# A change to a kernel

A Trainium2 kernel in raw Bass. Each change is traced through the code before it is run; then its result is given, and at the end why.

## The inputs

From the reference program:

~~~python
kernel_name = 'mk_gnn_resnorm_d1_gnn_r32_a82b99'
~~~

The reference program's inputs, by name, type and shape:

~~~text
x: float32 [3125, 128]
src: int32 [50000]
dst: int32 [50000]
edge_type_5: int32 [50000]
L0_gnn_W_Q: float32 [5, 8, 128, 16]
L0_gnn_W_K: float32 [5, 8, 128, 16]
L0_gnn_W_V: float32 [5, 8, 128, 16]
L0_gnn_attn_bias: float32 [5, 8]
L0_gnn_out_proj_w: float32 [128, 128]
L0_gnn_out_proj_b: float32 [128]
L0_gnn_ln_gamma: float32 [128]
L0_gnn_ln_beta: float32 [128]
~~~

## The kernel

This version passes the check below. Parts that the changes do not touch are left out, as marked.

~~~python
from contextlib import ExitStack
import concourse.bass as bass
from concourse import mybir
F32 = mybir.dt.float32
BF16 = mybir.dt.bfloat16
I32 = mybir.dt.int32
ALU = mybir.AluOpType
ACT = mybir.ActivationFunctionType
AX_X = mybir.AxisListType.X
P = 128
BIG = 1.0e30
def gnn_layer(nc, x, src, dst, etype, w_q, w_k, w_v, attn_bias, out_w, out_b, gamma, beta, out):
    N, HID = x.shape
    E = src.shape[0]
    R, H, _, D = w_q.shape
    RH = R * H
    TILES = -(-N // P)
    NPAD = TILES * P
    LASTN = N - (TILES - 1) * P
    ROWS = -(-E // P)
# ... lines 21 to 23 left out
    STEPS = -(-(ROWS + TILES - 1) // (2 * B)) * 2 * B
    NB = STEPS // B
    NI = NB // 2
    ROWT = -(-STEPS // P)
    RROWS = ROWS + 1
    KW = HID + H
# ... lines 30 to 38 stand in the diff
    DLOC_DONE = ADDR_DONE + 7
    SHIFT_DONE = DLOC_DONE + 3
    CHK_P = max(p for p in range(1, P + 1) if E % p == 0)
# ... lines 42 to 48 stand in the diff
    v_tab = nc.dram_tensor("v_table", [NPAD * R, HID], F32).ap()
    q_tab = nc.dram_tensor("q_table", [NPAD * R, HID], F32).ap()
    dflat = nc.dram_tensor("local_dst", [1, ROWT * P * P + 2], F32).ap()
    pen_rows = nc.dram_tensor("run_penalty", [1, ROWT * P * P], F32).ap()
    with ExitStack() as ctx:
        def sb(name, shape, dt=F32):
            return ctx.enter_context(nc.sbuf_tensor(name, shape, dt))
        def sem(name):
            return ctx.enter_context(nc.semaphore(name))
# ... lines 58 to 63 stand in the diff
        iota_i = sb("iota_i", [P, P], I32)
        ident = sb("ident", [P, P])
        ones = sb("ones", [P, P])
        step_id = sb("step_id", [P, ROWT])
        step_i = sb("step_i", [P, ROWT], I32)
        crow_i = sb("crow_i", [1, RROWS], I32)
# ... lines 70 to 86 stand in the diff
        cplus = sb("cplus", [1, RROWS])
        row_f = sb("row_f", [P, ROWT])
        row_i = sb("row_i", [P, ROWT], I32)
        tile_f = sb("tile_f", [P, ROWT])
        addr2 = sb("addr2", [P, ROWT, 2])
        addr_row = sb("addr_row", [1, 2, ROWT * P], I32)
        rel_row = sb("rel_row", [1, STEPS], I32)
# ... lines 94 to 110 left out
        erf = flat_p[:, 0:6 * ROWT * P].rearrange("p (n k e) -> p n k e", n=6, k=ROWT)
# ... lines 112 to 123 left out
        dst_f, lo_f, hi_f, before, rank, spot_f = (flat_l[:, 5 * TILES + n:5 * TILES + n + 1] for n in range(6))
# ... lines 125 to 144 left out
        att = sb("att", [P, 2, B, H])
        node_max = sb("node_max", [P, (TILES + B - 1) * RH])
        node_sum = sb("node_sum", [P, (TILES + B - 1) * RH])
        node3 = sb("node3", [P, TILES * R, 3, H], BF16)
        agg = logit[:].rearrange("p s h -> p (s h)")[:, 0:TILES * HID].rearrange("p (t c) -> p t c", t=TILES)
        hh = prob[:].rearrange("p s h -> p (s h)")[:, 0:TILES * HID].rearrange("p (t c) -> p t c", t=TILES)
        sq = work[:, 0:TILES * HID].rearrange("p (t c) -> p t c", t=TILES)
        agt = sb("agt", [P, 2, P])
# ... lines 153 to 163 stand in the diff
            "nden_rdy split d_oh d_ohtp d_oht d_ex d_sel "
            "vist_ready v0 v1 v2 v3 wv_ready v_mm agg_rdy "
            "o_tr o_cp o_mm o_ev fin s_out sq_ask sq_got pool_turn act_turn sp_turn pe_turn dve_turn").split()}
        CREDIT = 4
        def upto(b):
            return b + CREDIT + 1
        x_full = x[0:(TILES - 1) * P, :].rearrange("(t p) d -> p t d", p=P)
        out_full = out[0:(TILES - 1) * P, :].rearrange("(t p) d -> p t d", p=P)
        block = ctx.enter_context(nc.Block())
        def pairs(engine, first, end, batch):
            with engine.Fori(first // 2, end // 2) as i:
                for j in range(2):
                    batch(2 * i + j, j)
        def end_slot(b):
            return (2, 0, 1, 3)[b % 4]
        def fours(engine, batch):
            with engine.Fori(0, (LAG - 2) // 4) as i:
                for q in range(4):
                    batch(4 * i + q + NB - LAG, q)
        def short_of(engine):
            return engine.value_load(long_i[0:1, 1:2], min_val=0, max_val=1)
        def long_of(engine):
# ... lines 186 to 191 stand in the diff
            sp.dma_start(chk[CHK_P - 1:CHK_P, CHK_C:CHK_C + 1], dst[E - 1:E].rearrange("(p c) -> p c", p=1)).then_inc(s["s_chk"], 16)
            sp.wait_ge(s["s_pad"], 2)
            for n, a in enumerate((src, dst, etype)):
                sp.dma_start(rec[0:FULL, n * P:(n + 1) * P], a[0:FULL * P].rearrange("(c e) -> c e", e=P)).then_inc(s["s_rec"], 16)
                sp.dma_start(rec[FULL:FULL + 1, n * P:n * P + TAIL], a[FULL * P:E].rearrange("(c e) -> c e", c=1)).then_inc(s["s_rec"], 16)
                sp.dma_start(rec[FULL:FULL + 1, n * P + TAIL:(n + 1) * P], pad_row[:, n * P + TAIL:(n + 1) * P]).then_inc(s["s_rec"], 16)
            sp.dma_start(rec[ROWS:RROWS, :], pad_row[:, :]).then_inc(s["s_rec"], 16)
            sp.wait_ge(s["s_rec"], 160)
            sp.wait_ge(s["flag_rdy"], 1)
            with sp.If(sp.value_load(unsorted_i[0:1, 0:1], min_val=0, max_val=1) > 0):
                with sp.Fori(0, ROWS) as n:
                    sp.wait_ge(s["sort_add"], n + 1)
                    sp.sem_inc(s["sp_turn"], 1)
                    sp.dma_start(edge3, rec[bass.ds(n, 1), :].rearrange("c (a e) -> e (c a)", a=3), allow_slow_non_contiguous=True).then_inc(s["sort_in"], 16)
                sp.wait_ge(s["sort_add"], ROWS + 1)
                with sp.Fori(0, ROWS) as n:
                    sp.wait_ge(s["sort_placed"], n + 1)
                    sp.sem_inc(s["sp_turn"], 1)
                    sp.dma_start(edge3, rec[bass.ds(n, 1), :].rearrange("c (a e) -> e (c a)", a=3), allow_slow_non_contiguous=True).then_inc(s["sort_in"], 16)
                sp.wait_ge(s["sort_placed"], ROWS + 1)
                sp.dma_start(rec[0:ROWS, :], srt).then_inc(s["sort_back"], 16)
# ... lines 213 to 218 stand in the diff
            sp.dma_start(dflat[:, ROWT * P * P + 1:ROWT * P * P + 2], neg5[:, 1:2]).then_inc(s["s_dfl"], 16)
# ... lines 220 to 262 stand in the diff
            sp.wait_ge(s["s_out"], 32)
        @block.gpsimd
        def _(pool):
            nc.gpsimd.memset(pad_row[:, 0:3 * P], 0).then_inc(s["s_ip"], 1)
            pool.wait_ge(s["s_ip"], 1)
            nc.gpsimd.memset(pad_row[:, P:2 * P], NPAD - 1).then_inc(s["s_pad"], 1)
            nc.gpsimd.memset(neg5[:], -5.0e5).then_inc(s["s_pad"], 1)
            nc.gpsimd.iota(iota_i[:], [[1, P]], base=0, channel_multiplier=0).then_inc(s["s_const"], 1)
            nc.gpsimd.iota(crow_i[:], [[1, RROWS]], base=0, channel_multiplier=0).then_inc(s["s_const"], 1)
            nc.gpsimd.iota(step_i[:], [[P, ROWT]], base=0, channel_multiplier=1).then_inc(s["s_const"], 1)
            nc.gpsimd.memset(zeros[:], 0.0)
            nc.gpsimd.memset(ones[:], 1.0).then_inc(s["s_const"], 1)
            nc.gpsimd.memset(ident[:], 0.0).then_inc(s["s_id"], 1)
            pool.wait_ge(s["s_id"], 1)
            nc.gpsimd.affine_select(out=ident[:], in_=ident[:], compare_op=ALU.not_equal, fill=1.0, base=0,
                                    pattern=[[-1, P]], channel_multiplier=1).then_inc(s["s_id"], 1)
            pool.wait_ge(s["flag_rdy"], 1)
            with pool.If(pool.value_load(unsorted_i[0:1, 0:1], min_val=0, max_val=1) > 0):
                pool.sem_inc(s["sort_placed"], 1)
# ... lines 282 to 285 left out
                with pool.Fori(0, ROWS) as n:
                    pool.wait_ge(s["sort_spot"], n + 1)
                    pool.sem_inc(s["pool_turn"], 1)
                    for a in range(3):
                        nc.gpsimd.indirect_dma_start(srt.rearrange("c (w o) -> (c w) o", o=1), bass.IndirectOffsetOnAxis(ap=spot[:, a:a + 1], axis=0),
                                                     edge3[:, a:a + 1], None).then_inc(s["sort_out"], 16)
                    pool.wait_ge(s["sort_out"], 48 * n + 48)
                    pool.sem_inc(s["sort_placed"], 1)
            pool.wait_ge(s["in_order"], 1)
            pool.wait_ge(s["sch"], ROWI_DONE)
# ... lines 296 to 303 stand in the diff
                    pool.wait_ge(s["ist_ready"], upto(b))
                    pool.sem_inc(s["pool_turn"], 1)
                    done = s["kq0"] if j == 0 else s["kq1"]
# ... lines 307 to 312 stand in the diff
                    pool.sem_inc(s["pool_turn"], 1)
                    for k in range(B):
                        nc.gpsimd.indirect_dma_start(vg[:, q, k, :], None, v_tab,
                                                     bass.IndirectOffsetOnAxis(ap=ist[:, q // 2, q % 2, k:k + 1], axis=0)).then_inc(s[f"v{q}"], 16)
        @block.scalar
# ... lines 318 to 348 stand in the diff
                nc.scalar.copy(ist[:, j, 1, :], qidx[:, bass.ds(B * b, B)]).then_inc(s["ist_ready"], 1)
            stage_indices(0, 0)
            stage_indices(1, 1)
            def logits_batch(b, j):
                act.wait_ge(s["logit_done"], upto(b))
                act.sem_inc(s["act_turn"], 1)
                stage_indices(b + 2, j)
            def last_edges(b, j):
                act.wait_ge(s["tmax_mm"], upto(b - 2))
                act.wait_ge(s["fb_ready"], upto(b))
                act.sem_inc(s["act_turn"], 1)
                for k in range(B):
                    last = nc.scalar.activation(fe[:, j, k, :], back_ps[:, (j * B + k) * RH:(j * B + k + 1) * RH], ACT.Copy,
                                                scale=islast[:, bass.ds(B * b + k, 1)])
                last.then_inc(s["fe_ready"], 1)
            def one_hot_back(b, j):
                act.wait_ge(s["c_ex"], upto(b - 2))
                act.wait_ge(s["c_ohtp"], upto(b))
                nc.scalar.copy(oht[:, j, :, :].rearrange("p b n -> p (b n)"), turn_ps[j]).then_inc(s["c_oht"], 1)
            def exponential(b, j):
# ... lines 369 to 374 stand in the diff
                one_hot_back(b - LAG + 1, 1 - j)
                last_edges(b, j)
            def logits_only(b, j):
                logits_batch(b, j)
                last_edges(b, j)
# ... lines 380 to 386 stand in the diff
                pairs(act, LAG, NB, both_batches)
            with act.If(long_of(act) > 0):
                pairs(act, LAG, NB, logits_only)
                one_hot_back(0, 0)
                pairs(act, 0, NB - LAG, softmax_only)
# ... lines 392 to 394 left out
            def stage_value_indices(b, q):
                nc.scalar.copy(ist[:, q // 2, q % 2, :], kidx[:, bass.ds(B * b, B)]).then_inc(s["vist_ready"], 1)
            for q in range(2):
                stage_value_indices(q, q)
            with act.Fori(0, NB // 4) as i:
                for q in range(4):
                    b = 4 * i + q
                    act.wait_ge(s["wv_ready"], upto(b - 2))
                    act.sem_inc(s["act_turn"], 1)
# ... lines 404 to 406 left out
                    nc.scalar.copy(oht_v[:, q % 2, :, :].rearrange("p b n -> p (b n)"), bank[7]).then_inc(s["d_oht"], 1)
            for t in range(TILES):
# ... lines 409 to 411 left out
                nc.scalar.copy(agt[:, t % 2, :], bank[t % 2][:, 0:P]).then_inc(s["o_cp"], 1)
# ... lines 413 to 416 left out
        def _(pe):
            mm = nc.tensor.matmul
            for name in ("mlt_ready", "fb_ready", "tmax_mm", "c_ohtp", "c_ex", "c_den", "d_ohtp", "d_ex", "v_mm"):
                pe.sem_inc(s[name], CREDIT)
            def addrs_of(which, b):
                return nc.values_load_multi_w_load_instructions(
                    addr_row[0:1, which, bass.ds(B * b, B)], engines=[mybir.EngineType.PE], min_val=0,
                    max_val=(TILES - 1) * (P if which else RH), skip_runtime_bounds_check_because="tiles are clamped to TILES - 1 when the schedule is made")[1]
            def window_addrs_of(b):
                return nc.values_load_multi_w_load_instructions(
# ... lines 427 to 434 stand in the diff
            pe.wait_ge(s["flag_rdy"], 1)
            with pe.If(pe.value_load(unsorted_i[0:1, 0:1], min_val=0, max_val=1) > 0):
                with pe.Fori(0, ROWS) as n:
                    pe.wait_ge(s["sort_oh"], n + 1)
                    pe.sem_inc(s["pe_turn"], 1)
                    mm(bank[1][:, 0:TILES], oh_lo, oh_hi, start=True, stop=True).then_inc(s["sort_cnt"], 1)
# ... lines 441 to 443 left out
                mm(bank[2][:, 0:TILES], above, count, start=False, stop=True).then_inc(s["sort_start"], 1)
                with pe.Fori(0, ROWS) as n:
                    pe.wait_ge(s["sort_oh"], n + ROWS + 1)
                    pe.sem_inc(s["pe_turn"], 1)
                    mm(bank[1][:, 0:TILES], oh_lo, oh_hi, start=True, stop=True).then_inc(s["sort_cnt"], 1)
                    nc.tensor.transpose(bank[3][:, 0:P], oh_lo, ident[:])
                    nc.tensor.transpose(bank[3][:, P:2 * P], dst_rep, ident[:]).then_inc(s["sort_t"], 1)
                    pe.wait_ge(s["sort_tc"], n + 1)
                    pe.sem_inc(s["pe_turn"], 1)
# ... lines 453 to 495 stand in the diff
                pe.wait_ge(s["ml_ready"], upto(b))
                pe.sem_inc(s["pe_turn"], 1)
                for k in range(B):
                    last = nc.tensor.transpose(ml_ps[j][0:RH, k * P:(k + 1) * P], ml[:, j, k, :, :].rearrange("p r h -> p (r h)"), ident[:])
                last.then_inc(s["mlt_ready"], 1)
            def maxima_back(b, j):
                pe.wait_ge(s["fe_ready"], upto(b - 2))
                pe.wait_ge(s["f_ready"], upto(b))
                pe.sem_inc(s["pe_turn"], 1)
                for k in range(B):
                    last = nc.tensor.transpose(back_ps[:, (j * B + k) * RH:(j * B + k + 1) * RH], fwd[:, j, k * P:(k + 1) * P], ident[0:RH, 0:RH])
                last.then_inc(s["fb_ready"], 1)
            def to_nodes(window, at, one_hot, values, done):
                mm(window, zeros[0:1, 0:P], zeros[0:1, :], start=True, stop=True)
                for k in range(B):
                    last = mm(window[:, bass.ds(at[k], RH)], one_hot[:, k, :], values[:, k, :],
                              start=False, stop=True, skip_group_check=True)
                last.then_inc(done, 1)
            def maxima_to_nodes(b, j):
                at = window_addrs_of(b)
                pe.wait_ge(s["oh_ready"], upto(b))
                pe.wait_ge(s["t_acc"], upto(b))
                pe.wait_ge(s["fe_ready"], upto(b))
                pe.sem_inc(s["pe_turn"], 1)
                to_nodes(win_t, at, oh[:, j, :, :], fe[:, j, :, :], s["tmax_mm"])
            def sums_to_nodes(b, j, slot):
# ... lines 522 to 524 left out
                pe.sem_inc(s["pe_turn"], 1)
                to_nodes(win_d, at, oh[:, slot, :, :], pm[:, j, :, :, :].rearrange("p b r h -> p b (r h)"), s["c_den"])
            def turn_c(b, j, slot):
                pe.wait_ge(s["c_oht"], upto(b - 2))
                pe.wait_ge(s["c_oh"], upto(b))
                for k in range(B):
                    last = nc.tensor.transpose(turn_ps[j][:, k * P:(k + 1) * P], oh[:, slot, k, :], ident[:])
                last.then_inc(s["c_ohtp"], 1)
            def expand_c(b, j, maxima):
# ... lines 534 to 537 left out
                pe.sem_inc(s["pe_turn"], 1)
                for k in range(B):
                    last = mm(exp_ps[:, k * RH:(k + 1) * RH], oht[:, j, k, :], node_max[:, bass.ds(at[k], RH)], start=True, stop=True)
                last.then_inc(s["c_ex"], 1)
            def both_batches(b, j, first=False):
                masked_logits(b, j)
                if not first:
                    sums_to_nodes(b - LAG - 1, 1 - j, 3 - j)
                maxima_to_nodes(b - 1, 1 - j)
# ... lines 547 to 556 stand in the diff
                    sums_to_nodes(b - 1, 1 - j, 3 - j)
# ... lines 558 to 565 stand in the diff
                expand_c(0, 0, LAG - 3)
                both_batches(LAG, 0, True)
                both_batches(LAG + 1, 1)
                pairs(pe, LAG + 2, NB, both_batches)
                maxima_to_nodes(NB - 1, 1)
            with pe.If(long_of(pe) > 0):
                pairs(pe, LAG, NB, logits_only)
                maxima_to_nodes(NB - 1, 1)
# ... lines 574 to 587 left out
            def turn_and_expand_d(b, q):
                pe.wait_ge(s["d_sel"], upto(b - 1))
                pe.wait_ge(s["d_oh"], upto(b))
                for k in range(B):
                    last = nc.tensor.transpose(bank[7][:, k * P:(k + 1) * P], oh[:, q, k, :], ident[:])
                last.then_inc(s["d_ohtp"], 1)
                at = addrs_of(0, b)
                pe.wait_ge(s["d_oht"], upto(b))
                pe.sem_inc(s["pe_turn"], 1)
                for k in range(B):
                    last = mm(bank[7][:, 3 * k * RH:3 * (k + 1) * RH], oht_v[:, q % 2, k, :],
                              node3[:].rearrange("p g n h -> p (g n h)")[:, bass.ds(at[k] * 3, 3 * RH)], start=True, stop=True)
                last.then_inc(s["d_ex"], 1)
            def aggregate(b, q):
                at = addrs_of(1, b)
                pe.wait_ge(s["wv_ready"], upto(b))
                pe.sem_inc(s["pe_turn"], 1)
                for k in range(B):
                    last = mm(agg_ps[:, bass.ds(at[k], HID)], oh[:, q, k, :], prod[:, q % 2, k, :],
                              start=False, stop=True, skip_group_check=True)
                last.then_inc(s["v_mm"], 1)
# ... lines 609 to 617 left out
            def project(t):
# ... lines 619 to 621 left out
                mm(bank[2 + t % 2][:, 0:HID], agt[:, t % 2, :], wo_t[:], start=True, stop=True).then_inc(s["o_mm"], 1)
            pe.wait_ge(s["agg_rdy"], 1)
            for t in range(TILES):
                if t >= 2:
                    pe.wait_ge(s["o_cp"], t - 1)
                nc.tensor.transpose(bank[t % 2][:, 0:P], agg[:, t, :], ident[:]).then_inc(s["o_tr"], 1)
# ... lines 628 to 631 left out
        def _(dve):
            V = nc.vector
            for name in ("logit_done", "ml_ready", "oh_ready", "f_ready", "t_acc", "d_acc", "c_oh", "c_sel", "c_z", "c_pm", "d_oh", "d_sel", "wv_ready"):
                dve.sem_inc(s[name], CREDIT)
# ... lines 636 to 648 left out
            dve.wait_ge(s["s_const"], 4)
            dve.wait_ge(s["flag_rdy"], 1)
            with dve.If(dve.value_load(unsorted_i[0:1, 0:1], min_val=0, max_val=1) > 0):
# ... lines 652 to 664 left out
                dve.sem_inc(s["sort_add"], 1)
                with dve.Fori(0, ROWS) as n:
# ... lines 667 to 669 left out
                    dve.sem_inc(s["sort_oh"], 1)
# ... lines 671 to 678 left out
                dve.sem_inc(s["sort_base"], 1)
# ... lines 680 to 683 left out
                with dve.Fori(0, ROWS) as n:
                    c = Chain("sort_dve", PLACE * n + SPLIT * ROWS)
                    split_edge(c, n + ROWS)
                    V.tensor_scalar(dst_rep, ones[:], dst_f, None, ALU.mult).then_inc(s["sort_oh"], 1)
# ... lines 688 to 704 left out
                    dve.sem_inc(s["sort_spot"], 1)
                    V.tensor_tensor(start, start, bank[1][:, 0:TILES], ALU.add).then_inc(s["sort_add"], 1)
            sch = Chain("sch")
            dve.wait_ge(s["s_lastd"], 16)
# ... lines 709 to 715 left out
            for k in range(ROWT):
                V.tensor_scalar(less[:, k, :], bank[0][:, 0:RROWS], step_id[:, k:k + 1], None, ALU.is_lt).then_inc(s["dve_turn"], 1)
            dve.wait_ge(s["dve_turn"], ROWT)
# ... lines 719 to 721 left out
            assert sch.n == ROWI_DONE
            sch.link(V.tensor_tensor(tile_f[:], step_id[:], row_f[:], ALU.subtract))
            sch.link(V.tensor_scalar(tile_f[:], tile_f[:], float(TILES - 1), None, ALU.min))
            sch.link(V.tensor_scalar(addr2[:, :, 0], tile_f[:], float(RH), None, ALU.mult))
            sch.link(V.tensor_scalar(addr2[:, :, 1], tile_f[:], float(P), None, ALU.mult))
# ... lines 727 to 733 stand in the diff
            V.memset(acc_row[:, 0:1], 0).then_inc(s["addr_rdy"], 1)
            V.tensor_copy(acc_row[:, 1:NB + 1], by_batch[:, :, 0]).then_inc(s["addr_rdy"], 1)
            V.tensor_tensor(spans[:], addr_row[:, 0, 0:STEPS - SPAN - 1], addr_row[:, 0, SPAN + 1:STEPS], ALU.is_equal).then_inc(s["addr_rdy"], 1)
            dve.wait_ge(s["addr_rdy"], 6)
            V.tensor_reduce(fell[0:1, :], spans[:], AX_X, ALU.max).then_inc(s["addr_rdy"], 1)
            dve.wait_ge(s["addr_rdy"], 7)
# ... lines 740 to 746 left out
            sch.link(V.tensor_tensor(erf[:, 1, :, :], erf[:, 1, :, :], esf[:, :, 2, :], ALU.add))
            sch.link(V.tensor_copy(erf[:, 2, :, :], esf[:, :, 2, :]))
            sch.link(V.tensor_tensor(erf[:, 3, :, :], esf[:, :, 1, :], addr2[:, :, 1:2].broadcast_to((P, ROWT, P)), ALU.subtract))
            assert sch.n == DLOC_DONE
            dve.wait_ge(s["s_shl"], 32)
            sch.link(V.tensor_tensor(erf[:, 4, :, :], erf[:, 3, :, :], shl[:, 1, :, :], ALU.not_equal))
            sch.link(V.tensor_tensor(erf[:, 5, :, :], erf[:, 3, :, :], shl[:, 0, :, :], ALU.not_equal))
            sch.link(V.tensor_scalar(erf[:, 5, :, :], erf[:, 5, :, :], -BIG, None, ALU.mult))
# ... lines 755 to 791 stand in the diff
                    last = V.tensor_scalar(oh[:, slot, k, :], iota_n[:], dloc[:, bass.ds(B * b + k, 1)], None, ALU.is_equal)
                last.then_inc(done, 1)
            def per_type(t, b):
                return t[:, bass.ds(B * b, B), :].unsqueeze(3).broadcast_to((P, B, R, H))
            PER_B = 2
            def logits_batch(b, j):
# ... lines 798 to 801 left out
                V.tensor_tensor(logit[:, bass.ds(B * b, B), :], lsum[:, j, :, :], kg[:, j, :, HID:KW], ALU.add).then_inc(s["logit_done"], 1)
# ... lines 803 to 808 left out
            def scan(b, j):
                dve.wait_ge(s["f_ready"], upto(b - 1))
# ... lines 811 to 813 left out
                V.tensor_tensor_scan(fwd[:, j, :], pen_s[:, j, :], ml_ps[j][0:RH, :], fwd[:, 1 - j, B * P - 1:B * P],
                                     ALU.add, ALU.max).then_inc(s["f_ready"], 1)
            def take_window(b, nodes, window, summed, taken):
                at = dve.value_load(acc_row[0:1, bass.ds(b, 1)], min_val=0, max_val=(TILES - 1) * RH)
                dve.wait_ge(taken, upto(b - 1))
                dve.sem_inc(s["dve_turn"], 1)
                dve.wait_ge(summed, upto(b - 1))
                dve.sem_inc(s["dve_turn"], 1)
                V.tensor_tensor(nodes[:, bass.ds(at, WIN)], nodes[:, bass.ds(at, WIN)], window, ALU.add).then_inc(taken, 1)
            def pick_type(c, b, sel, src_bank, parts, tsel, expanded, taken):
# ... lines 824 to 827 left out
                dve.sem_inc(taken, 1)
# ... lines 829 to 836 left out
            def exponentials_by_type(b, j):
                dve.wait_ge(s["c_den"], upto(b - 2))
                dve.wait_ge(s["c_p"], upto(b))
                V.tensor_tensor(pm[:, j, :, :, :], prob[:, bass.ds(B * b, B), :].unsqueeze(2).broadcast_to((P, B, R, H)),
                                per_type(tmask, b), ALU.mult).then_inc(s["c_pm"], 1)
# ... lines 842 to 856 left out
            def logits_only(b, j):
                logits_batch(b, j)
                scan(b, j)
                take_max(b)
            def softmax_only(b, j):
                shifted_logits(b, j)
                next_one_hots(b, j)
# ... lines 864 to 869 stand in the diff
                pairs(dve, LAG, NB, both_batches)
                take_max(NB)
            with dve.If(long_of(dve) > 0):
                pairs(dve, LAG, NB, logits_only)
                take_max(NB)
                one_hots(0, 2, s["c_oh"])
                pairs(dve, 0, NB - LAG, softmax_only)
# ... lines 877 to 898 left out
            V.memset(psum[:, 0:7 * 512], 0.0).then_inc(s["nden_rdy"], 1)
            PER_D = 5
            def value_batch(b, j, slot, ahead, landed):
# ... lines 902 to 908 left out
                V.tensor_tensor(prod[:, j, :, :].rearrange("p b (h d) -> p (b h) d", h=H), vg[:, slot, :, :].rearrange("p b (h d) -> p (b h) d", h=H),
                                att[:, j, :, :].rearrange("p b h -> p (b h)").unsqueeze(2).broadcast_to((P, B * H, D)), ALU.mult).then_inc(s["wv_ready"], 1)
# ... lines 911 to 922 left out
            dve.wait_ge(s["s_x"], 32)
            dve.wait_ge(s["s_vecs"], 48)
# ... lines 925 to 933 left out
            def centre_and_scale(n):
# ... lines 935 to 940 left out
                dve.sem_inc(s["sq_ask"], 1)
# ... lines 942 to 967 left out
~~~

## The check

Each version is built for the chip and then run in the instruction-level simulator with its race detector on. The run must end, and the outputs must be finite and agree with the reference within bounds. A version can fail by a data race, a semaphore race, a deadlock, NaN or inf, wrong values, a read of memory that it has not written, or a refusal by the build. The simulator fills memory that was never written with NaN and refuses most reads of bytes that still belong to an earlier tile.

## Change 1, to the kernel above

~~~diff
--- before.py
+++ after.py
@@ -30,9 +30,8 @@
     LAG = 26
     SPAN = B * (LAG - 3) - (B - 1)
     WIN = B * RH
-    SCALE = 1.0 / (D ** 0.5)
-    DVE_R = list(range(0, R, 2))
-    ACT_R = list(range(1, R, 2))
+    HALF = 1.0 / D ** 0.25
+    EARLY1, EARLY2, EARLY3 = 4, 6, 8
     CPLUS_DONE = 3
     ROWI_DONE = CPLUS_DONE + 5
     ADDR_DONE = ROWI_DONE + 4
@@ -42,7 +41,7 @@
     CHK_C = E // CHK_P
     assert CHK_C + 10 <= ROWT * 3 * P
     assert HID == P and H * D == P and 0 < TAIL < P and B * P == 512
-    assert LAG % 4 == 2 and NB % 2 == 0 and SPAN + 1 < STEPS
+    assert LAG == TILES + 1 and LAG % 4 == 2 and NB % 2 == 0 and SPAN + 1 < STEPS
     rec = nc.dram_tensor("edge_rows", [RROWS, 3 * P], I32).ap()
     srt = nc.dram_tensor("sorted_edge_rows", [ROWS, 3 * P], I32).ap()
     k_tab = nc.dram_tensor("k_table", [NPAD * R, KW], F32).ap()
@@ -58,6 +57,7 @@
         psum = ctx.enter_context(nc.psum_tensor("psum", [P, 8 * 512], F32))
         bank = [psum[:, 512 * n:512 * (n + 1)] for n in range(8)]
         ml_ps, back_ps, win_t = (bank[0], bank[1]), bank[2], bank[3][:, 0:WIN]
+        v_ps = [psum[:, 512 * n:512 * n + R * HID] for n in (4, 6)]
         turn_ps, exp_ps, win_d = (bank[4], bank[5]), bank[6], bank[7][:, 0:WIN]
         agg_ps = psum[:, 0:TILES * HID]
         iota_n = sb("iota_n", [P, P])
@@ -70,17 +70,18 @@
         pad_row = sb("pad_row", [1, 3 * P], I32)
         neg5 = sb("neg5", [1, 2])
         x_n = sb("x_n", [P, TILES, HID])
+        xt_all = x_n
         xs = sb("xs", [P, 2, HID])
         xt = sb("xt", [P, 2, P])
-        w_all = sb("w_all", [P, R, 3, HID])
+        w_kq = sb("w_kq", [P, R, 2, HID])
+        w_val = sb("w_val", [P, R, HID])
         wo_raw = sb("wo_raw", [P, HID])
         wo_t = sb("wo_t", [P, HID])
         ob_all = sb("ob_all", [P, HID])
         ga_all = sb("ga_all", [P, HID])
         be_all = sb("be_all", [P, HID])
-        kst = sb("kst", [P, 2, R, KW])
-        vst = sb("vst", [P, 2, R, HID])
-        qst = sb("qst", [P, 2, R, HID])
+        kqst = sb("kqst", [P, 2, R, 2, KW])
+        vst = sb("vst", [P, 2, R * HID])
         last_i = sb("last_i", [1, RROWS], I32)
         tile_i = sb("tile_i", [1, RROWS], I32)
         crow = sb("crow", [1, RROWS])
@@ -153,11 +154,11 @@
         mu = sb("mu", [P, TILES])
         var = sb("var", [P, TILES])
         s = {n: sem(n) for n in (
-            "s_x s_xs0 s_xs1 s_w s_wo s_vecs s_bias s_pad s_ip s_rec s_lastd s_const s_id s_wot "
+            "s_x s_xs0 s_xs1 s_w s_wv s_wo s_vecs s_bias s_pad s_ip s_rec s_lastd s_const s_id s_wot "
             "s_chk chk_done fell_ps flag_rdy in_order sort_mask sort_in sort_dve sort_oh sort_zero sort_cnt sort_add sort_base sort_start "
             "sort_t sort_tc sort_rk sort_spot sort_out sort_placed sort_back "
             "sch sch_ps s_erow s_dfl s_shl s_prow pen0 pen1 addr_ps addr_rdy tr_ps tr_sb edges_rdy zero_rdy "
-            "xt_ps xt_sb tab_mm tab_dve tab_act tab_out0 tab_out1 "
+            "xt_ps xt_sb tab_mm tab_act tab_out0 tab_out1 v_in v_mul v_out vst0 vst1 x_room "
             "ist_ready kq0 kq1 logit_done ml_ready oh_ready mlt_ready f_ready fb_ready fe_ready tmax_mm "
             "long_rdy t_acc d_acc win_zero dve_b dve_c dve_d dve_v dve_t "
             "c_oh c_ohtp c_oht c_ex c_sel c_z c_p c_pm c_den "
@@ -186,6 +187,25 @@
             return engine.value_load(long_i[0:1, 0:1], min_val=0, max_val=1)
         @block.sync
         def _(sp):
+            def load_tile(t, j):
+                sp.dma_start(xs[:, j, :], x[bass.ds(t * P, P), :]).then_inc(s["s_xs0"] if j == 0 else s["s_xs1"], 16)
+            def store_tile(t, j):
+                done = s["tab_out0"] if j == 0 else s["tab_out1"]
+                sp.wait_ge(s["tab_act"], R * (t + 1))
+                sp.sem_inc(s["sp_turn"], 1)
+                sp.dma_start(k_tab[bass.ds(t * (P * R), P * R), :].rearrange("(p r) c -> p r c", r=R), kqst[:, j, :, 0, :]).then_inc(done, 16)
+                sp.dma_start(q_tab[bass.ds(t * (P * R), P * R), :].rearrange("(p r) c -> p r c", r=R), kqst[:, j, :, 1, 0:HID]).then_inc(done, 16)
+            def next_tile(t, j):
+                sp.wait_ge(s["xt_ps"], t + 1)
+                sp.sem_inc(s["sp_turn"], 1)
+                load_tile(t + 2, j)
+                store_tile(t, j)
+            def early(first, end):
+                with sp.Fori(first // 2, end // 2) as i:
+                    for j in range(2):
+                        next_tile(2 * i + j, j)
+            load_tile(0, 0)
+            load_tile(1, 1)
             sp.dma_start(chk[:, 0:CHK_C], dst.rearrange("(p c) -> p c", p=CHK_P)).then_inc(s["s_chk"], 16)
             sp.dma_start(chk[0:CHK_P - 1, CHK_C:CHK_C + 1], dst[CHK_C:E].rearrange("(p c) -> p c", c=CHK_C)[:, 0:1],
                          allow_slow_non_contiguous=True).then_inc(s["s_chk"], 16)
@@ -213,6 +233,8 @@
                 sp.wait_ge(s["sort_back"], 16)
             sp.sem_inc(s["in_order"], 1)
             sp.dma_start(last_i[:], rec.rearrange("c e -> e c")[2 * P - 1:2 * P, :], allow_slow_non_contiguous=True).then_inc(s["s_lastd"], 16)
+            sp.wait_ge(s["s_bias"], 32 * R)
+            early(0, EARLY1)
             sp.wait_ge(s["sch"], DLOC_DONE)
             sp.dma_start(dflat[:, 1:ROWT * P * P + 1].rearrange("o (k p e) -> (o p) k e", k=ROWT, e=P), erf[:, 3, :, :]).then_inc(s["s_dfl"], 16)
             sp.dma_start(dflat[:, 0:1], neg5[:, 0:1]).then_inc(s["s_dfl"], 16)
@@ -220,43 +242,41 @@
             sp.wait_ge(s["s_dfl"], 48)
             sp.dma_start(shl[:, 0, :, :], dflat[:, 0:ROWT * P * P].rearrange("o (k p e) -> (o p) k e", k=ROWT, e=P)).then_inc(s["s_shl"], 16)
             sp.dma_start(shl[:, 1, :, :], dflat[:, 2:ROWT * P * P + 2].rearrange("o (k p e) -> (o p) k e", k=ROWT, e=P)).then_inc(s["s_shl"], 16)
+            early(EARLY1, EARLY2)
             sp.wait_ge(s["sch"], SHIFT_DONE)
             sp.dma_start(pen_rows.rearrange("o (k p e) -> (o p) k e", k=ROWT, e=P), erf[:, 5, :, :]).then_inc(s["s_prow"], 16)
-            def load_tile(t, j):
-                sp.dma_start(xs[:, j, :], x[bass.ds(t * P, P), :]).then_inc(s["s_xs0"] if j == 0 else s["s_xs1"], 16)
-            def store_tile(t, j):
-                done = s["tab_out0"] if j == 0 else s["tab_out1"]
-                sp.wait_ge(s["tab_dve"], len(DVE_R) * (t + 1))
-                sp.sem_inc(s["sp_turn"], 1)
-                sp.wait_ge(s["tab_act"], len(ACT_R) * (t + 1))
-                sp.sem_inc(s["sp_turn"], 1)
-                sp.dma_start(k_tab[bass.ds(t * (P * R), P * R), :].rearrange("(p r) c -> p r c", r=R), kst[:, j, :, :]).then_inc(done, 16)
-                sp.dma_start(v_tab[bass.ds(t * (P * R), P * R), :].rearrange("(p r) c -> p r c", r=R), vst[:, j, :, :]).then_inc(done, 16)
-                sp.dma_start(q_tab[bass.ds(t * (P * R), P * R), :].rearrange("(p r) c -> p r c", r=R), qst[:, j, :, :]).then_inc(done, 16)
-            load_tile(0, 0)
-            load_tile(1, 1)
-            with sp.Fori(0, TILES // 2 - 1) as i:
+            early(EARLY2, EARLY3)
+            with sp.Fori(EARLY3 // 2, TILES // 2 - 1) as i:
                 for j in range(2):
-                    sp.wait_ge(s["xt_ps"], 2 * i + j + 1)
-                    sp.sem_inc(s["sp_turn"], 1)
-                    load_tile(2 * i + j + 2, j)
-                    store_tile(2 * i + j, j)
+                    next_tile(2 * i + j, j)
             sp.wait_ge(s["xt_ps"], TILES - 2)
             sp.dma_start(xs[0:LASTN, 0, :], x[(TILES - 1) * P:N, :]).then_inc(s["s_xs0"], 16)
             for t in range(TILES - 3, TILES):
                 store_tile(t, t % 2)
-            sp.dma_start(x_n[:, 0:TILES - 1, :], x_full).then_inc(s["s_x"], 16)
-            sp.dma_start(x_n[0:LASTN, TILES - 1, :], x[(TILES - 1) * P:N, :]).then_inc(s["s_x"], 16)
             def load_penalty(b, j):
                 sp.dma_start(pen_s[:, j, :], pen_rows[:, bass.ds(B * P * b, B * P)].broadcast_to((RH, B * P))).then_inc(s["pen0"] if j == 0 else s["pen1"], 16)
             sp.wait_ge(s["s_prow"], 16)
             load_penalty(0, 0)
             load_penalty(1, 1)
-            with sp.Fori(0, NI - 1) as i:
-                for j in range(2):
-                    sp.wait_ge(s["f_ready"], upto(2 * i + j))
-                    sp.sem_inc(s["sp_turn"], 1)
-                    load_penalty(2 * i + j + 2, j)
+            def next_penalty(b, j):
+                sp.wait_ge(s["f_ready"], upto(b))
+                sp.sem_inc(s["sp_turn"], 1)
+                load_penalty(b + 2, j)
+            def store_values(t, j):
+                sp.wait_ge(s["v_out"], t + 1)
+                sp.sem_inc(s["sp_turn"], 1)
+                sp.dma_start(v_tab[bass.ds(t * (P * R), P * R), :].rearrange("(p r) c -> p r c", r=R),
+                             vst[:, j, :].rearrange("p (r c) -> p r c", r=R)).then_inc(s["vst0"] if j == 0 else s["vst1"], 16)
+            def penalty_and_values(b, j):
+                next_penalty(b, j)
+                store_values(b - 1, 1 - j)
+            next_penalty(0, 0)
+            penalty_and_values(1, 1)
+            pairs(sp, 2, LAG, penalty_and_values)
+            pairs(sp, LAG, NB - 2, next_penalty)
+            sp.wait_ge(s["x_room"], 1)
+            sp.dma_start(x_n[:, 0:TILES - 1, :], x_full).then_inc(s["s_x"], 16)
+            sp.dma_start(x_n[0:LASTN, TILES - 1, :], x[(TILES - 1) * P:N, :]).then_inc(s["s_x"], 16)
             sp.wait_ge(s["fin"], 1)
             sp.dma_start(out_full, sq[:, 0:TILES - 1, :]).then_inc(s["s_out"], 16)
             sp.dma_start(out[(TILES - 1) * P:N, :], sq[0:LASTN, TILES - 1, :]).then_inc(s["s_out"], 16)
@@ -296,8 +316,8 @@
             for k in range(ROWT):
                 nc.gpsimd.indirect_dma_start(erow[:, k, :, :].rearrange("p a e -> p (a e)"), None, rec,
                                              bass.IndirectOffsetOnAxis(ap=row_i[:, k:k + 1], axis=0)).then_inc(s["s_erow"], 16)
-            pool.wait_ge(s["tab_out0"], 48 * (TILES - TILES // 2))
-            pool.wait_ge(s["tab_out1"], 48 * (TILES // 2))
+            pool.wait_ge(s["tab_out0"], 32 * (TILES - TILES // 2))
+            pool.wait_ge(s["tab_out1"], 32 * (TILES // 2))
             with pool.Fori(0, NI) as i:
                 for j in range(2):
                     b = 2 * i + j
@@ -307,6 +327,8 @@
                     for k in range(B):
                         nc.gpsimd.indirect_dma_start(kg[:, j, k, :], None, k_tab, bass.IndirectOffsetOnAxis(ap=ist[:, j, 0, k:k + 1], axis=0)).then_inc(done, 16)
                         nc.gpsimd.indirect_dma_start(qg[:, j, k, :], None, q_tab, bass.IndirectOffsetOnAxis(ap=ist[:, j, 1, k:k + 1], axis=0)).then_inc(done, 16)
+            pool.wait_ge(s["vst0"], 16 * (TILES - TILES // 2))
+            pool.wait_ge(s["vst1"], 16 * (TILES // 2))
             with pool.Fori(0, NB // 4) as i:
                 for q in range(4):
                     pool.wait_ge(s["vist_ready"], upto(4 * i + q))
@@ -318,31 +340,37 @@
         def _(act):
             for name in ("ist_ready", "fe_ready", "c_oht", "c_p", "d_oht", "vist_ready"):
                 act.sem_inc(s[name], CREDIT)
+            for r in range(R):
+                for n, w in ((0, w_k), (1, w_q)):
+                    act.dma_start(w_kq[:, r, n, :].rearrange("k (h d) -> k h d", h=H), w[r].rearrange("h k d -> k h d")).then_inc(s["s_w"], 16)
             for j in range(2):
                 for r in range(R):
-                    act.dma_start(kst[:, j, r, HID:KW], attn_bias[r:r + 1, :].broadcast_to((P, H))).then_inc(s["s_bias"], 16)
-            for n, w in ((0, w_k), (1, w_v), (2, w_q)):
-                for r in range(R):
-                    act.dma_start(w_all[:, r, n, :].rearrange("k (h d) -> k h d", h=H), w[r].rearrange("h k d -> k h d")).then_inc(s["s_w"], 16)
+                    act.dma_start(kqst[:, j, r, 0, HID:KW], attn_bias[r:r + 1, :].broadcast_to((P, H))).then_inc(s["s_bias"], 16)
+            for r in range(R):
+                act.dma_start(w_val[:, r, :].rearrange("k (h d) -> k h d", h=H), w_v[r].rearrange("h k d -> k h d")).then_inc(s["s_wv"], 16)
             act.dma_start(wo_raw[:], out_w).then_inc(s["s_wo"], 16)
             for t, v in ((ob_all, out_b), (ga_all, gamma), (be_all, beta)):
                 act.dma_start(t[:], v.rearrange("(a c) -> a c", a=1).broadcast_to((P, HID))).then_inc(s["s_vecs"], 16)
-            def table_tile(t, j, free):
+            def transposed_in(t, j):
                 act.wait_ge(s["xt_ps"], t + 1)
-                nc.scalar.copy(xt[:, j, :], bank[5 + j][:, 0:P]).then_inc(s["xt_sb"], 1)
+                act.sem_inc(s["act_turn"], 1)
+                nc.scalar.copy(xt_all[:, bass.ds(t, 1), :].rearrange("p o c -> p (o c)"), bank[2][:, 0:P])
+                nc.scalar.copy(xt[:, j, :], bank[2][:, 0:P]).then_inc(s["xt_sb"], 1)
+            def tables_out(t, j, free):
                 if free is not None:
                     act.wait_ge(*free)
-                for r in ACT_R:
+                for r in range(R):
                     act.wait_ge(s["tab_mm"], R * t + r + 1)
-                    nc.scalar.copy(kst[:, j, r, 0:HID], bank[r][:, 0:HID])
-                    nc.scalar.copy(vst[:, j, r, :], bank[r][:, HID:2 * HID])
-                    nc.scalar.mul(qst[:, j, r, :], bank[r][:, 2 * HID:3 * HID], SCALE).then_inc(s["tab_act"], 1)
+                    nc.scalar.mul(kqst[:, j, r, :, 0:HID], bank[3 + r][:, 0:2 * HID].rearrange("p (a c) -> p a c", a=2), HALF).then_inc(s["tab_act"], 1)
+            transposed_in(0, 0)
             for t in range(2):
-                table_tile(t, t, None)
+                transposed_in(t + 1, 1 - t)
+                tables_out(t, t, None)
             with act.Fori(1, TILES // 2) as i:
                 for j in range(2):
-                    table_tile(2 * i + j, j, (s["tab_out0"] if j == 0 else s["tab_out1"], 48 * i))
-            table_tile(TILES - 1, 0, (s["tab_out0"], 48 * (TILES // 2)))
+                    transposed_in(2 * i + j + 1, 1 - j)
+                    tables_out(2 * i + j, j, (s["tab_out0"] if j == 0 else s["tab_out1"], 32 * i))
+            tables_out(TILES - 1, 0, (s["tab_out0"], 32 * (TILES // 2)))
             act.wait_ge(s["edges_rdy"], 1)
             def stage_indices(b, j):
                 nc.scalar.copy(ist[:, j, 0, :], kidx[:, bass.ds(B * b, B)])
@@ -369,6 +397,18 @@
                 act.wait_ge(s["c_z"], upto(b))
                 act.sem_inc(s["act_turn"], 1)
                 nc.scalar.activation(prob[:, bass.ds(B * b, B), :], zed[:, j, :, :], ACT.Exp).then_inc(s["c_p"], 1)
+            def value_in(t, j):
+                nc.scalar.copy(xt[:, j, :], xt_all[:, bass.ds(t, 1), :].rearrange("p o c -> p (o c)")).then_inc(s["v_in"], 1)
+            def value_out(t, j, free):
+                if free is not None:
+                    act.wait_ge(*free)
+                    act.sem_inc(s["act_turn"], 1)
+                act.wait_ge(s["v_mul"], t + 1)
+                nc.scalar.copy(vst[:, j, :], v_ps[j]).then_inc(s["v_out"], 1)
+            def logits_and_values(b, j, first=False):
+                logits_only(b, j)
+                value_out(b - 1, 1 - j, None if first else (s["vst1"] if j == 0 else s["vst0"], 8 * (b - 2 + j)))
+                value_in(b, j)
             def both_batches(b, j):
                 logits_batch(b, j)
                 exponential(b - LAG, j)
@@ -380,7 +420,18 @@
             def softmax_only(b, j):
                 one_hot_back(b + 1, 1 - j)
                 exponential(b, j)
-            pairs(act, 0, LAG, logits_only)
+            act.wait_ge(s["xt_sb"], TILES)
+            logits_only(0, 0)
+            value_in(0, 0)
+            logits_and_values(1, 1, True)
+            logits_and_values(2, 0, True)
+            logits_and_values(3, 1)
+            with act.Fori(2, LAG // 2 - 1) as i:
+                for j in range(2):
+                    logits_and_values(2 * i + j, j)
+            logits_and_values(LAG - 2, 0)
+            logits_only(LAG - 1, 1)
+            value_out(TILES - 1, 0, (s["vst0"], 16 * ((TILES - 1) // 2)))
             act.wait_ge(s["long_rdy"], 1)
             with act.If(short_of(act) > 0):
                 one_hot_back(0, 0)
@@ -427,8 +478,6 @@
                     rel_row[0:1, bass.ds(B * b, B)], engines=[mybir.EngineType.PE], min_val=0, max_val=WIN - RH,
                     skip_runtime_bounds_check_because="a step is at most one node tile on from the step before")[1]
             pe.wait_ge(s["s_id"], 2)
-            pe.wait_ge(s["s_wo"], 16)
-            nc.tensor.transpose(bank[7][:, 0:P], wo_raw[:], ident[:]).then_inc(s["s_wot"], 1)
             pe.wait_ge(s["s_const"], 4)
             pe.wait_ge(s["chk_done"], 2)
             mm(bank[0][0:1, 0:1], fell[0:CHK_P, :], ones[0:CHK_P, 0:1], start=True, stop=True).then_inc(s["fell_ps"], 1)
@@ -453,43 +502,52 @@
                     mm(bank[2][:, 0:TILES], oh_lo_t, start, start=True, stop=True).then_inc(s["sort_rk"], 1)
             pe.wait_ge(s["sch"], CPLUS_DONE)
             mm(bank[0][:, 0:RROWS], ones[0:1, :], cplus[:], start=True, stop=True).then_inc(s["sch_ps"], 1)
+            def transpose_tile(t, j, loads):
+                pe.wait_ge(s["s_xs0"] if j == 0 else s["s_xs1"], loads)
+                nc.tensor.transpose(bank[2][:, 0:P], xs[:, j, :], ident[:]).then_inc(s["xt_ps"], 1)
+            def multiply_tile(t, j, first=False):
+                for r in range(R):
+                    if not first:
+                        pe.wait_ge(s["tab_act"], R * t - R + r + 1)
+                    mm(bank[3 + r][:, 0:2 * HID], xt[:, j, :], w_kq[:, r, :, :].rearrange("k a c -> k (a c)"),
+                       start=True, stop=True).then_inc(s["tab_mm"], 1)
+            def table_tile(t, j, loads, first=False):
+                pe.wait_ge(s["xt_sb"], t + 1)
+                transpose_tile(t + 1, 1 - j, loads)
+                multiply_tile(t, j, first)
+            def early(first, end):
+                with pe.Fori(first // 2, end // 2) as i:
+                    for j in range(2):
+                        table_tile(2 * i + j, j, 16 * (i + 1 + j))
+            transpose_tile(0, 0, 16)
+            pe.wait_ge(s["s_w"], 32 * R)
+            table_tile(0, 0, 16, True)
+            table_tile(1, 1, 32)
+            early(2, EARLY1)
             pe.wait_ge(s["sch"], ADDR_DONE)
             for n in range(2):
                 for k in range(ROWT):
-                    last = mm(bank[1 + n][0:1, k * P:(k + 1) * P], addr2[:, k, n:n + 1], ident[:], start=True, stop=True)
+                    last = mm(bank[1 - n][0:1, k * P:(k + 1) * P], addr2[:, k, n:n + 1], ident[:], start=True, stop=True)
             last.then_inc(s["addr_ps"], 1)
             for n in range(5):
                 if n == 0:
+                    early(EARLY1, EARLY2)
                     pe.wait_ge(s["sch"], DLOC_DONE)
                 if n == 4:
+                    early(EARLY2, EARLY3)
                     pe.wait_ge(s["sch"], SHIFT_DONE)
                 if n >= 2:
                     pe.wait_ge(s["tr_sb"], n - 1)
                 for k in range(ROWT):
-                    last = nc.tensor.transpose(bank[3 + n % 2][:, k * P:(k + 1) * P], erf[:, n, k, :], ident[:])
+                    last = nc.tensor.transpose(bank[n % 2][:, k * P:(k + 1) * P], erf[:, n, k, :], ident[:])
                 last.then_inc(s["tr_ps"], 1)
-            pe.wait_ge(s["s_w"], 48 * R)
-            pe.wait_ge(s["edges_rdy"], 1)
-            def table_tile(t, j, loads, first):
-                pe.wait_ge(s["s_xs0"] if j == 0 else s["s_xs1"], loads)
-                if not first:
-                    pe.wait_ge(s["xt_sb"], t)
-                nc.tensor.transpose(bank[5 + j][:, 0:P], xs[:, j, :], ident[:]).then_inc(s["xt_ps"], 1)
-                pe.wait_ge(s["xt_sb"], t + 1)
-                for r in range(R):
-                    if not first:
-                        if r in DVE_R:
-                            pe.wait_ge(s["tab_dve"], len(DVE_R) * t - len(DVE_R) + DVE_R.index(r) + 1)
-                        else:
-                            pe.wait_ge(s["tab_act"], len(ACT_R) * t - len(ACT_R) + ACT_R.index(r) + 1)
-                    mm(bank[r][:, 0:3 * HID], xt[:, j, :], w_all[:, r, :, :].rearrange("k a c -> k (a c)"),
-                       start=True, stop=True).then_inc(s["tab_mm"], 1)
-            for t in range(2):
-                table_tile(t, t, 16, t == 0)
-            with pe.Fori(1, TILES // 2) as i:
-                for j in range(2):
-                    table_tile(2 * i + j, j, 16 * i + 16, False)
-            table_tile(TILES - 1, 0, 16 * (TILES // 2 + 1), False)
+            early(EARLY3, TILES - 1)
+            pe.wait_ge(s["xt_sb"], TILES)
+            multiply_tile(TILES - 1, 0)
+            pe.wait_ge(s["s_wo"], 16)
+            pe.wait_ge(s["tr_sb"], 5)
+            nc.tensor.transpose(bank[0][:, 0:P], wo_raw[:], ident[:]).then_inc(s["s_wot"], 1)
+            pe.wait_ge(s["s_wv"], 16 * R)
             pe.wait_ge(s["zero_rdy"], 1)
             def masked_logits(b, j):
                 pe.wait_ge(s["f_ready"], upto(b - 2))
@@ -547,10 +605,23 @@
                 turn_c(b - LAG + 1, 1 - j, 3 - j)
                 maxima_back(b, j)
                 expand_c(b - LAG + 1, 1 - j, b - 2)
+            def multiply_values(t, j, first):
+                if not first:
+                    pe.wait_ge(s["v_out"], t - 1)
+                    pe.sem_inc(s["pe_turn"], 1)
+                pe.wait_ge(s["v_in"], t + 1)
+                mm(v_ps[j][:, 0:512], xt[:, j, :], w_flat[:, 0:512], start=True, stop=True)
+                mm(v_ps[j][:, 512:R * HID], xt[:, j, :], w_flat[:, 512:R * HID], start=True, stop=True).then_inc(s["v_mul"], 1)
+            w_flat = w_val[:].rearrange("p r c -> p (r c)")
             def logits_only(b, j, first=False):
                 masked_logits(b, j)
                 if not first:
                     maxima_to_nodes(b - 1, 1 - j)
+                maxima_back(b, j)
+            def logits_and_values(b, j, first=False):
+                masked_logits(b, j)
+                maxima_to_nodes(b - 1, 1 - j)
+                multiply_values(b - 1, 1 - j, first)
                 maxima_back(b, j)
             def softmax_only(b, j, first=False):
                 if not first:
@@ -558,8 +629,11 @@
                 turn_c(b + 1, 1 - j, 3 - j)
                 expand_c(b + 1, 1 - j, NB - 1)
             logits_only(0, 0, True)
-            logits_only(1, 1)
-            pairs(pe, 2, LAG, logits_only)
+            logits_and_values(1, 1, True)
+            logits_and_values(2, 0, True)
+            logits_and_values(3, 1)
+            pairs(pe, 4, LAG, logits_and_values)
+            pe.wait_ge(s["v_out"], TILES)
             pe.wait_ge(s["long_rdy"], 1)
             with pe.If(short_of(pe) > 0):
                 turn_c(0, 0, 2)
@@ -727,7 +801,7 @@
             assert sch.n == ADDR_DONE
             dve.wait_ge(s["addr_ps"], 1)
             V.tensor_copy(addr_row[:, 0, :], bank[1][0:1, :]).then_inc(s["addr_rdy"], 1)
-            V.tensor_copy(addr_row[:, 1, :], bank[2][0:1, :]).then_inc(s["addr_rdy"], 1)
+            V.tensor_copy(addr_row[:, 1, :], bank[0][0:1, :]).then_inc(s["addr_rdy"], 1)
             dve.wait_ge(s["addr_rdy"], 2)
             by_batch = addr_row[:, 0, 0:STEPS].rearrange("o (b k) -> o b k", k=B)
             V.tensor_tensor(rel_row[:].rearrange("o (b k) -> o b k", k=B), by_batch, by_batch[:, :, 0:1].broadcast_to((1, NB, B)), ALU.subtract).then_inc(s["addr_rdy"], 1)
@@ -755,37 +829,20 @@
             assert sch.n == SHIFT_DONE
             for n, t in enumerate((kidx, qidx, ety, dloc, islast)):
                 dve.wait_ge(s["tr_ps"], n + 1)
-                V.tensor_copy(t[:], bank[3 + n % 2]).then_inc(s["tr_sb"], 1)
+                V.tensor_copy(t[:], bank[n % 2]).then_inc(s["tr_sb"], 1)
             dve.wait_ge(s["tr_sb"], 5)
             for r in range(R):
                 V.tensor_scalar(tmask[:, :, r], ety[:, 0:STEPS], float(r), None, ALU.is_equal).then_inc(s["dve_turn"], 1)
             dve.wait_ge(s["dve_turn"], ROWT + R)
             V.tensor_scalar(tpen[:], tmask[:], 1.0, BIG, ALU.subtract, ALU.mult).then_inc(s["edges_rdy"], 1)
             dve.wait_ge(s["s_wot"], 1)
-            V.tensor_copy(wo_t[:], bank[7][:, 0:P]).then_inc(s["dve_turn"], 1)
+            V.tensor_copy(wo_t[:], bank[0][:, 0:P]).then_inc(s["dve_turn"], 1)
             V.memset(fwd[:, 1, B * P - 1:B * P], -BIG).then_inc(s["dve_turn"], 1)
-            V.memset(x_n[:, TILES - 1, :], 0.0).then_inc(s["dve_turn"], 1)
-            dve.wait_ge(s["s_bias"], 32 * R)
-            def table_tile(t, j, free):
-                if free is not None:
-                    dve.wait_ge(*free)
-                for r in DVE_R:
-                    dve.wait_ge(s["tab_mm"], R * t + r + 1)
-                    V.tensor_copy(kst[:, j, r, 0:HID], bank[r][:, 0:HID])
-                    V.tensor_copy(vst[:, j, r, :], bank[r][:, HID:2 * HID])
-                    V.tensor_scalar(qst[:, j, r, :], bank[r][:, 2 * HID:3 * HID], SCALE, None, ALU.mult).then_inc(s["tab_dve"], 1)
-            for t in range(2):
-                table_tile(t, t, None)
-            with dve.Fori(1, TILES // 2) as i:
-                for j in range(2):
-                    table_tile(2 * i + j, j, (s["tab_out0"] if j == 0 else s["tab_out1"], 48 * i))
-            table_tile(TILES - 1, 0, (s["tab_out0"], 48 * (TILES // 2)))
             V.memset(node_max[:], 0.0).then_inc(s["win_zero"], 1)
             V.memset(node_sum[:], 0.0).then_inc(s["win_zero"], 1)
-            V.memset(win_d, 0.0).then_inc(s["win_zero"], 1)
-            dve.wait_ge(s["tab_act"], len(ACT_R) * TILES)
+            dve.wait_ge(s["tab_act"], R * TILES)
             V.memset(win_t, 0.0).then_inc(s["zero_rdy"], 1)
-            dve.wait_ge(s["win_zero"], 3)
+            dve.wait_ge(s["win_zero"], 2)
             dve.wait_ge(s["zero_rdy"], 1)
             def one_hots(b, slot, done):
                 for k in range(B):
@@ -864,6 +921,10 @@
                 exponentials_by_type(b, j)
                 take_sum(b)
             pairs(dve, 0, LAG, logits_only)
+            dve.wait_ge(s["v_out"], TILES)
+            V.memset(win_d, 0.0).then_inc(s["win_zero"], 1)
+            V.memset(x_n[:, TILES - 1, :], 0.0).then_inc(s["x_room"], 1)
+            dve.wait_ge(s["win_zero"], 3)
             dve.wait_ge(s["long_rdy"], 1)
             with dve.If(short_of(dve) > 0):
                 one_hots(0, 2, s["c_oh"])
~~~

### Trace

1. The hunks, in order.
 - Constants: SCALE and the DVE_R/ACT_R split go; HALF and EARLY1..3 = 4, 6, 8 come. The new assert fixes LAG == TILES + 1.
 - Buffers: `v_ps` on banks 4-5 and 6-7, `xt_all = x_n`, `w_kq`/`w_val`, `kqst`, `vst`.
 - Semaphores: `s_wv v_in v_mul v_out vst0 vst1 x_room` come and `tab_dve` goes.
 - SP: x tiles load first, k/q stores move into the schedule, and v stores and the x_n load sit among or after the penalties.
 - Pool: counts become 32 per tile, and there are new waits on vst0/vst1.
 - ACT: evicts every k/q table, keeps transposed x, and produces values in batches 1..25.
 - PE: table work is interleaved with the schedule, address and turn banks become 0/1, and `wo_raw` is transposed later.
 - DVE: table work goes, and the win_d and x_n memsets move after batch 25.

2. Sizes. LAG = 26, so TILES = 25, matching the odd-tile tail of the old code. B = 4 and P = 128. The old `bank[r]` beside `bank[5 + j]` bounds R at 5, so `bank[3 + r]` ends at bank 7. The slice `512:R*HID` means R = 5, giving 640 columns: one matmul of 512 in bank 4 (or 6) and one of 128 in bank 5 (or 7), each inside one bank as the Trainium skill's PSUM page requires. The k/q matmul writes 256 columns. `kqst` adds 2·R·H floats over kst+qst, which is small. About six semaphores are added net; the printed lists stay well below 256.

3. Scaling. Both k and q are multiplied by `HALF = 1.0 / D ** 0.25`, so the product carries D^-0.5, the old factor on q alone. Bias columns `kqst[:, j, r, 0, HID:KW]` are not touched by the mul, whose output stops at HID. SP waits `s["s_bias"], 32 * R` before the first store, and 2R DMAs of 16 reach it. The q half's columns HID:KW are never written, but the q store reads only 0:HID.

4. Loads and transposes. `table_tile(t)` transposes t+1. With t = 2i the next tile uses slot 1 and its load number is i+1: 16(i+1), as written for j = 0. With t = 2i+1 slot 0 needs i+2 loads, as written for j = 1. At t = 23, i = 11, the wait is 208, which is 13 loads: tiles 0, 2, ..., 24. SP loads t+2 only after xt_ps ≥ t+1. Its loop ends at tile 21 (which loads 23), then tile 24 waits xt_ps ≥ 23, after tile 22 left slot 0. Stores 22..24 follow, so every tile is stored once.

5. Is the single bank 2 safe? PE waits `xt_sb, t + 1` before transposing t+1, and ACT attaches that increment to the second of two copies on a strict FIFO queue. The xt slot for t+1 was last read by the matmuls of t-1; ACT has already waited for all tab_mm of t-1 inside tables_out(t-1). Bank 3+r is rewritten for t after tab_act ≥ R(t-1)+r+1. For kqst, tile 2i+j waits 32i, two DMAs for each of i earlier stores; tile 24 waits 384, the twelve stores of tiles 0..22. No later store on that slot can be in flight to meet the count early.

6. Does the interleaving deadlock? SP's `early(0, 4)` needs PE tiles 0..3. PE runs these before `sch ADDR_DONE`, and tiles 4 and 5 are loaded by next_tile(2) and (3). `s_lastd`, which the schedule needs, is issued before. PE's `early(4, 6)` needs tile 6, loaded by SP's next_tile(4) after DLOC_DONE; the printed DVE chain after `addr_ps` takes nothing from PE before DLOC_DONE, and the old PE also went straight from addr_ps to that wait. Lines 740-746 are left out. SP issues both shl DMAs before its `early(4, 6)`, so DVE reaches SHIFT_DONE. That lies before any `tr_ps` wait, so PE standing at n = 2 for `tr_sb` is released. PE's `early(6, 8)` needs tile 8, which SP loads after SHIFT_DONE. No cycle appears.

7. Banks 0 and 1. Address n = 0 goes to bank 1 and n = 1 to bank 0; DVE reads `bank[1]` and `bank[0]` to match. Bank 0 held the schedule rows, read by `less` before ROWI_DONE, earlier than ADDR_DONE. Turn n = 0 overwrites bank 0 after DLOC_DONE, later in DVE order than `addr_rdy 2`. From n = 2, `tr_sb n-1` frees the bank. The wo transpose waits tr_sb 5, the copy of n = 4 out of bank 0. DVE copies wo_t before the memset that gives zero_rdy, and PE waits zero_rdy before ml_ps reuses bank 0. The sort's use of banks 2 and 3 ends before CPLUS_DONE.

8. Hand-over from tables to values. DVE waits tab_act = 125 before clearing win_t in bank 3, and PE waits zero_rdy, so ACT's reads of banks 3..7 are finished. xt_all slices were all written under xt_sb; ACT waits `xt_sb, TILES` before value_in(0). Batches 0..25 use banks 0, 1, 2 and 3, leaving 4..7 for v_ps. The softmax uses of banks 4..7 come after PE's `v_out, TILES`.

9. Value loop by hand. PE batch b multiplies t = b-1; ACT value_out(b-1) precedes value_in(b).
 - b = 1: PE waits v_in 1, given by value_in(0). v_mul becomes 1 and ACT evicts slot 0.
 - b = 3: PE waits v_out 1, so slot 0 is free; ACT waits vst0 ≥ 8·(3-2+1) = 16, the store of tile 0.
 - b = 12: slot 1, vst1 ≥ 80, five stores (tiles 1, 3, 5, 7, 9), and tile 11 follows.
 - b = 24: vst1 ≥ 176, eleven stores, tiles 1..21, and tile 23 follows.
 - b = 25: value_out(24) waits vst0 ≥ 192, twelve stores, tiles 0..22.

 value_in covers 0..24 and multiply 0..24. xt[j] is rewritten for b after v_mul ≥ b, so the matmul of b-2 is done.

10. Could SP, ACT, PE and DVE form a ring here? SP batch b loads penalty b+2 and only then waits v_out b. The scan of b therefore needs v_out b-3, while ACT batch b-3 needs only fb_ready b-3 and v_mul b-3. PE puts multiply_values(b-1) before maxima_back(b), and its v_in comes from the end of ACT's batch b-1, whose value_out(b-2) was multiplied in PE's batch b-1. All edges point to earlier batches, so it closes.

11. The x_n overlay. Suspicion: the memset or the x load lands over xt_all. DVE waits `v_out, TILES`, which comes after every value_in, then clears x_n's last tile with x_room; SP waits x_room before both x DMAs, so the clear precedes the partial last-tile load. win_d in bank 7 is cleared after the same wait, then `win_zero, 3`. PE's first sum into it needs c_pm from a later DVE instruction.

12. Pool waits 32·13 and 32·12 for k/q, then 16·13 and 16·12 for values. SP stores v 0 at b = 1 and v 1..24 over b = 2..25, so v_tab is complete before any gather. Penalty batches 0..NB-3 match the old loop.

13. Remaining doubt: left-out lines 94-110 and 112-123 hold scratch layouts. The shown erf and sort views lie in `flat_p` and `flat_l`, whose definitions are unseen; nothing printed places them in x_n, xs or xt. Other unseen readers of dve_turn or win_zero cannot be judged.

14. Weighing: no fault met. The riskiest new access is the x reload over xt_all, closed by `dve.wait_ge(s["v_out"], TILES)` before x_room. The forecast is that the version passes.

Verdict before the run: it passes the check (chance of passing: 83 in 100).

### Result

The version passed the check.

## Why change 1 passed

A near version failed with a semaphore race:

~~~text
SemaphoreRace: PE (I-1674) waits for semaphore $103 s_w >= 160, which can be met by Activation (I-643) (incremented it to 16), Activation (I-644) (incremented it to 32), Activation (I-645) (incremented it to 48), Activation (I-646) (incremented it to 64), Activation (I-647) (incremented it to 80), Activation (I-648) (incremented it to 96), Activation (I-649) (incremented it to 112), Activation (I-650) (incremented it to 128), Activation (I-651) (incremented it to 144), Activation (I-652) (incremented it to 160) and also by Activation (I-648) (incremented it to 96), Activation (I-649) (incremented it to 112), Activation (I-650) (incremented it to 128), Activation (I-651) (incremented it to 14 [cut]
~~~

From that version to this one:

~~~diff
--- before.py
+++ after.py
@@ -155,5 +155,5 @@
         var = sb("var", [P, TILES])
         s = {n: sem(n) for n in (
-            "s_x s_xs0 s_xs1 s_w s_wo s_vecs s_bias s_pad s_ip s_rec s_lastd s_const s_id s_wot "
+            "s_x s_xs0 s_xs1 s_w s_wv s_wo s_vecs s_bias s_pad s_ip s_rec s_lastd s_const s_id s_wot "
             "s_chk chk_done fell_ps flag_rdy in_order sort_mask sort_in sort_dve sort_oh sort_zero sort_cnt sort_add sort_base sort_start "
             "sort_t sort_tc sort_rk sort_spot sort_out sort_placed sort_back "
@@ -348,5 +348,5 @@
                     act.dma_start(kqst[:, j, r, 0, HID:KW], attn_bias[r:r + 1, :].broadcast_to((P, H))).then_inc(s["s_bias"], 16)
             for r in range(R):
-                act.dma_start(w_val[:, r, :].rearrange("k (h d) -> k h d", h=H), w_v[r].rearrange("h k d -> k h d")).then_inc(s["s_w"], 16)
+                act.dma_start(w_val[:, r, :].rearrange("k (h d) -> k h d", h=H), w_v[r].rearrange("h k d -> k h d")).then_inc(s["s_wv"], 16)
             act.dma_start(wo_raw[:], out_w).then_inc(s["s_wo"], 16)
             for t, v in ((ob_all, out_b), (ga_all, gamma), (be_all, beta)):
@@ -548,5 +548,5 @@
             pe.wait_ge(s["tr_sb"], 5)
             nc.tensor.transpose(bank[0][:, 0:P], wo_raw[:], ident[:]).then_inc(s["s_wot"], 1)
-            pe.wait_ge(s["s_w"], 48 * R)
+            pe.wait_ge(s["s_wv"], 16 * R)
             pe.wait_ge(s["zero_rdy"], 1)
             def masked_logits(b, j):
~~~

The near version broke at the split of the weight loads. PE now starts table matmuls early with `pe.wait_ge(s["s_w"], 32 * R)`, while `w_v` is loaded later on the same ACT queue. With R = 5 that wait is 160. It means "w_k and w_q have landed" only if every increment of `s_w` other than those of the ten `w_kq` DMAs (10 × 16 = 160) is ordered after the wait or after those ten increments.

In the near version the `w_val` DMAs also added to `s_w`, making 15 increments and 240 in all. Its message says `s_w >= 160` can be met by I-643 to I-652 and also by a set listed from I-648 on, cut off in print. The second set likely includes `w_val` loads in place of some `w_kq` loads. The Trainium skill's DMA page says completion is not FIFO per issuing engine, and that increments of a shared semaphore can fill a count before the earlier data has landed.

Here `.then_inc(s["s_wv"], 16)` with `pe.wait_ge(s["s_wv"], 16 * R)` gives the value weights their own count of 80. Both waits equal the full total of their semaphore, so each has one meaning. The rule comes from the message and that page.

On a chip. No chip run of this version is shown, and a pass in the simulator leaves that open.

The trace in hindsight. The forecast was right, but no step tested this risk: step 1 names `s_wv`, and no later step counts `s_w` or `s_wv`. Steps 5, 9 and 12 did count the other split semaphores correctly.

Step 10 is false in "needs only fb_ready b-3 and v_mul b-3". ACT's batch also waits `logit_done`, `tmax_mm` and, in `value_out`, `vst0` or `vst1`. For batch b-3 that last wait is for the store of tile b-6, issued in SP batch b-5, so that edge still points backwards. Its "All edges point to earlier batches" is too strong as well: `fb_ready` b and `v_mul` b reach ACT's batch b from PE's batch b. The printed waits of PE's batch b take nothing from ACT's batch b, so these edges close no ring.

Step 11's "needs c_pm" rests on left-out lines of `sums_to_nodes`. Step 6 leaned on left-out DVE lines. For the paths that ran, the pass settles, in the simulator, that the interleaving ends, and step 13's doubt about the scratch layouts.

To carry over. When a wait is moved ahead of some of the DMAs that share its semaphore, check that every increment it does not count is ordered after the wait or after the increments it counts; otherwise give the later loads that order or their own semaphore, or wait for the full total.
